# A change to a kernel

A Trainium2 kernel in raw Bass. Each change is traced through the code before it is run; then its result is given, and at the end why.

## The inputs

From the reference program:

~~~python
kernel_name = 'mk_xattn_seq_d2_seqx_r4_f3f353'
~~~

The reference program's inputs, by name, type and shape:

~~~text
x: float32 [8, 100, 512]
ctx_2048: float32 [8, 361, 512]
L0_xattn_w_q: float32 [512, 512]
L0_xattn_w_k: float32 [512, 512]
L0_xattn_w_v: float32 [512, 512]
L0_xattn_w_o: float32 [512, 512]
L0_xattn_alpha: float32 []
L1_xattn_ln1_scale: float32 [512]
L1_xattn_ln1_offset: float32 [512]
L1_xattn_wq1: float32 [512, 2048]
L1_xattn_bq1: float32 [2048]
L1_xattn_wk1: float32 [512, 2048]
L1_xattn_bk1: float32 [2048]
L1_xattn_wv1: float32 [512, 2048]
L1_xattn_bv1: float32 [2048]
L1_xattn_wo1: float32 [2048, 512]
L1_xattn_bo1: float32 [512]
L1_xattn_bias_k1: float32 [1, 1, 16, 128]
L1_xattn_bias_v1: float32 [1, 1, 16, 128]
L1_xattn_ln2_scale: float32 [512]
L1_xattn_ln2_offset: float32 [512]
L1_xattn_wq2: float32 [512, 2048]
L1_xattn_bq2: float32 [2048]
L1_xattn_wk2: float32 [512, 2048]
L1_xattn_bk2: float32 [2048]
L1_xattn_wv2: float32 [512, 2048]
L1_xattn_bv2: float32 [2048]
L1_xattn_wo2: float32 [2048, 512]
L1_xattn_bo2: float32 [512]
L1_xattn_bias_k2: float32 [1, 1, 16, 128]
L1_xattn_bias_v2: float32 [1, 1, 16, 128]
L1_xattn_ln_mlp_scale: float32 [512]
L1_xattn_ln_mlp_offset: float32 [512]
L1_xattn_w_fc1: float32 [512, 2048]
L1_xattn_b_fc1: float32 [2048]
L1_xattn_w_fc2: float32 [2048, 512]
L1_xattn_b_fc2: float32 [512]
~~~

## The kernel

This version passes the check below. Parts that the changes do not touch are left out, as marked.

~~~python
from contextlib import ExitStack
import numpy as np
import concourse.bass as bass
from concourse import mybir
F32 = mybir.dt.float32
F32R = mybir.dt.float32r
ACT = mybir.ActivationFunctionType
ALU = mybir.AluOpType
AX_X = mybir.AxisListType.X
P = 128
B, L, D = 8, 100, 512
S = 361
T = S + 1
H = 16
DC = D // P
HALVES = 2
TURNS = HALVES
NB = B // HALVES
N = NB * L
NQ = N // 2
CH = 121
CHUNKS = [(0, CH), (CH, CH), (2 * CH, T - 2 * CH)]
LAYERS = 2
FB = 16
# ... lines 25 to 31 left out
RING = SLOTS * L
# ... lines 33 to 35 left out
PT_STEP = BLK + 1
# ... lines 37 to 52 left out
PLACES = ["start"] + [(k, b, place) for k, b in STEPS for place in "amb"] + ["last turn", "end"]
KINDS = "qkvo"
def pieces(place):
    return [(word[0], int(word[1:])) for word in PIECES.get(place, "").split()]
ORDER = [piece for place in PLACES for piece in pieces(place)]
W_AT = {piece: i for i, piece in enumerate(ORDER)}
# ... lines 59 to 61 left out
W_LAYER = len(ORDER)
WBUFS = 4
KEYS = 4
# ... lines 65 to 70 left out
STAGES = 2
TURNED = [(k, b, x) for k, b in STEPS for x in range(len(UNITS[k]))]
SCORED = sorted(TURNED, key=lambda at: (at[0], *((at[2], at[1]) if at[0] in LATE and at[1] < 2 else (2, at[1])), at[2]))
T_AT = {at: i for i, at in enumerate(TURNED)}
S_AT = {at: i for i, at in enumerate(SCORED)}
S_LAYER = len(S_AT)
# ... lines 77 to 84 left out
    order, before = products("start"), []
    for k, b in STEPS:
        order += products((k, b, "a")) + products((k, b, "m")) + before + products((k, b, "b"))
        before = attended(k, b)
    return order + products("last turn") + before + products("end")
MADE = made_in_order()
M_AT = {made: i for i, made in enumerate(MADE)}
MBUFS = 5
UNIT_OF = [next(k for k, unit in enumerate(UNITS) if sum(BLOCKS[unit[-1]]) >= (h + 1) * L) for h in range(H)]
def build(nc, xT_d, ctxT_d, ctx_d, l0w_d, alpha_d, head_w_d, cols_d, rows_d, norm_d, mlp_w_d, mlp_b_d, out_d):
    s0_d = nc.dram_tensor("s0_scratch", (H * N,), F32).ap()
    diff_d = nc.dram_tensor("diff_scratch", (LAYERS * H, P), F32).ap()
    dv_d = nc.dram_tensor("dv_scratch", (2, LAYERS * H * P), F32).ap()
    with ExitStack() as ctx:
        def sb(name, shape, dt=F32, stack=ctx):
            return stack.enter_context(nc.sbuf_tensor(name, shape, dt))
        def split(name, shape, stack=ctx):
            return sb(name + "_hi", shape, F32R, stack), sb(name + "_lo", shape, F32R, stack)
        def sem(name):
            return ctx.enter_context(nc.semaphore(name))
# ... lines 105 to 108 left out
        alpha_col = sb("alpha_col", [P, 1])
# ... lines 110 to 113 left out
        mlp_b = sb("mlp_b", [P, FB])
        k_dot = sb("k_dot", [P, LAYERS * H])
        s0_bias = sb("s0_bias", [H, LAYERS])
        w0_hi, w0_lo = split("w0", [P, DC, LAYERS * H])
        s0_cols = sb("s0_cols", [P, len(BLOCKS), NB])
        xT = sb("xT", [P, DC, N])
        h_hi, h_lo = split("h", [P, DC, N])
        c_hi = sb("ctxT_hi", [P, DC, NB * T], F32R)
        r_hi = sb("ctx_rows_hi", [P, NB * 3, D], F32R)
# ... lines 123 to 126 left out
        r_lo = sb("ctx_rows_lo", [P, NB * 3, D], F32R)
# ... lines 128 to 133 left out
        with ExitStack() as single:
            q2_hi, q2_lo = split("q2", [P, DC, N], single)
            with ExitStack() as before_batches:
                l0w = [sb(f"l0w{j}", [P, DC, D], F32, before_batches) for j in range(4)]
            with ExitStack() as batches:
                x1 = sb("x1", [P, DC, N], F32, batches)
                x1_hi, x1_lo = split("x1", [P, DC, N], batches)
# ... lines 141 to 155 stand in the diff
            sb("norm_space", [P, 2 * 9 * NQ], F32, mlp)
            sb("before_g", [P, 2 * N], F32, mlp)
            g_hi, g_lo = split("g", [P, 2, N], mlp)
            mlp_stage2 = sb("mlp_stage2", [P, 2, D], F32, mlp)
            sb("before_w1", [P, NB * RING - 2 * D], F32, mlp)
# ... lines 161 to 166 left out
        with ExitStack() as layer_start:
            s0_rows = sb("s0_rows", [H, N], F32, layer_start)
        pT_hi, pT_lo = split("pT", [P, 3, WIDE])
        prob = sb("prob", [P, 2, T])
        pb3 = sb("pb3", [65, NB, RING], F32R)
# ... lines 172 to 180 stand in the diff
        def sems(names):
            return [sem(n) for n in names.split()]
        const_ready, const0, rows_clear = sems("const_ready const0 rows_clear")
        alpha_ld, cols_ld, mlp_b_ld = sems("alpha_ld cols_ld mlp_b_ld")
        x_ld = [sem(f"x_ld{j}") for j in range(2)]
# ... lines 186 to 188 left out
        l0w_ld = [sem(f"l0w_ld{j}") for j in range(2 * DC)]
        x_hi_s, x_lo_s, ct_hi_s, ct_lo_s, cr_hi_s, cr_lo_s = sems("x_hi_s x_lo_s ct_hi_s ct_lo_s cr_hi_s cr_lo_s")
        lw_mm, lw_hi, lw_lo, lq_mm, lq_hi, lq_lo, lr_mm, lr_hi, lr_done = sems(
# ... lines 192 to 194 left out
        rows_ld, diff_s, diff_out, kw_s, kw_sum, w0_hi_s, w0_s, kdot_s, kdot_done, b0_mm, b0_s = sems(
            "rows_ld diff_s diff_out kw_s kw_sum w0_hi_s w0_s kdot_s kdot_done b0_mm b0_s")
        kb_ld = [sem(f"kb_ld{j}") for j in range(KEYS)]
        norm_ld, n_mean, n_cen, n_sq, n_var, n_sd, n_rstd, n_scaled, n_hi, n_lo = sems(
            "norm_ld n_mean n_cen n_sq n_var n_sd n_rstd n_scaled n_hi n_lo")
        stage_ld = [sem(f"stage_ld{j}") for j in range(STAGES)]
        w_hi_s, stage_free = sems("w_hi_s stage_free")
        s0_mm, s0_row, s0_out, s0_ld = sems("s0_mm s0_row s0_out s0_ld")
        dv_hi_s, dv_lo_s, dv_out = sems("dv_hi_s dv_lo_s dv_out")
# ... lines 204 to 210 left out
        landed = sem("landed")
        def wait(eng, s, count):
            if count > 0:
                eng.wait_ge(s, count)
        def chunk(ap, c):
            return ap[:, c * P:(c + 1) * P]
# ... lines 217 to 232 left out
        def ring_parts(k):
            f0, f1 = BLOCKS[UNITS[k][0]][0], sum(BLOCKS[UNITS[k][-1]])
            turn = min(f1, (f0 // RING + 1) * RING)
# ... lines 236 to 260 left out
        def _(sp):
            def load_ctx_columns(use, b):
                sp.dma_start(c_in[:, :, b * T:(b + 1) * T], ctxT_d[use % TURNS * NB + b]).then_inc(ct_ld[b], 16)
            def load_ctx_rows(use, b):
                rows = ctx_d[use % TURNS * NB + b].rearrange("(t p) d -> p t d", p=CH)
                sp.dma_start(r_in[0:CH, 3 * b:3 * b + 3, :], rows).then_inc(cr_ld[b], 16)
            def load_stage(use, src):
                sp.dma_start(stage[use % STAGES][:, :], src).then_inc(stage_ld[use % STAGES], 16)
            def load_key_weights(i):
# ... lines 270 to 315 stand in the diff
                elif ph > 0:
                    sp.wait_ge(y_mm, ph * R_LAYER)
                else:
                    sp.wait_ge(rows_clear, 2)
                    sp.wait_ge(dv_out, 32)
                at = ((ph % LAYERS) * H + 2 * pair) * P
                for row, part in ((0, 0), (32, 0), (64, 1)):
                    sp.dma_start(dv3[row:row + 1, pair % 2, :].bitcast(F32), dv_d[part:part + 1, at:at + 2 * P])\
                      .then_inc(dv_ld[pair % 2], 16)
            for half in range(HALVES):
                for l in range(LAYERS):
# ... lines 327 to 333 stand in the diff
                    sp.dma_start(s0_d.rearrange("(h n) -> h n", n=N), s0_rows[:, :]).then_inc(s0_out, 16)
                    sp.wait_ge(s0_out, ph * 16 + 16)
                    whole = len(BLOCKS) - 1
                    rows0 = s0_d[0:whole * BLK * NB].rearrange("(j p b) -> p j b", p=BLK, b=NB)
                    rows1 = s0_d[whole * BLK * NB:H * N].rearrange("(p b) -> p b", b=NB)
# ... lines 339 to 348 left out
                for fb in range(FB):
# ... lines 350 to 353 left out
                    elif fb == 2:
                        sp.wait_ge(y_mm, (ph + 1) * R_LAYER)
                        if half + 1 < HALVES:
                            sp.dma_start(x_next[:, :, :], out_d[1]).then_inc(xn_ld, 16)
# ... lines 358 to 370 left out
        def _(pool):
            def copy(out, in_):
                return nc.gpsimd.tensor_tensor(out, in_, zero_col[0:in_.shape[0], :].broadcast_to(tuple(in_.shape)), ALU.add)
# ... lines 374 to 378 left out
            def ctx_rows_lo(use, b):
                at = slice(3 * b, 3 * b + 3)
                pool.wait_ge(cr_hi_s, use * NB + b + 1)
                nc.gpsimd.tensor_tensor(r_lo[0:CH, at, :], r_in[0:CH, at, :], r_hi[0:CH, at, :].bitcast(F32),
                                        ALU.subtract).then_inc(cr_lo_s, 1)
            def key_diff():
                pool.wait_ge(rows_ld, 16)
                nc.gpsimd.tensor_tensor(diff[:, :, :], rows_both[:, :, 1, :], rows_both[:, :, 0, :], ALU.subtract)\
                  .then_inc(diff_s, 1)
                pool.wait_ge(diff_s, 1)
                copy(dv_hi[:, :], diff[:, 1, :]).then_inc(dv_hi_s, 1)
                pool.wait_ge(dv_hi_s, 1)
                nc.gpsimd.tensor_tensor(dv_lo[:, :], diff[:, 1, :], dv_hi[:, :].bitcast(F32), ALU.subtract)\
                  .then_inc(dv_lo_s, 1)
                pool.wait_ge(cols_ld, 16)
                nc.gpsimd.tensor_tensor(k_dot[:, :], cols[:, BIAS_K, :], cols[:, BK, :], ALU.subtract).then_inc(kdot_s, 1)
# ... lines 395 to 403 stand in the diff
                held = stage[use % STAGES][:, :]
                hi, lo = w_hi[i % WBUFS][:, :], w_lo[i % WBUFS][:, :]
                pool.wait_ge(stage_ld[use % STAGES], use // STAGES * 16 + 16)
                if i >= WBUFS:
                    user = ORDER[i - WBUFS]
# ... lines 409 to 412 left out
                copy(hi, held).then_inc(w_hi_s, 1)
                pool.wait_ge(w_hi_s, ph * W_LAYER + i + 1)
                nc.gpsimd.tensor_tensor(lo, held, hi.bitcast(F32), ALU.subtract).then_inc(stage_free, 1)
            keys = iter(range(LAYERS * H))
            def some_key_weights(count):
                for _ in range(count):
                    key_weights(next(keys))
            key_diff()
# ... lines 421 to 445 stand in the diff
                            nc.gpsimd.memset(pb3[:, :, :].bitcast(F32), 0.0).then_inc(rows_clear, 1)
                        split_weights(ph, i)
# ... lines 448 to 468 left out
        def _(pe):
# ... lines 470 to 473 left out
            def product_of_norm(out, a_h, a_l, j, n):
# ... lines 475 to 478 left out
                for c in range(DC):
                    pe.wait_ge(n_lo, n_chunks(j, n, c))
                    mm = pe.matmul(out, a_h(c), h_lo[:, c, piece(n)], start=False, stop=(c == DC - 1))
                return mm
            def product(out, a_h, a_l, x_hi, x_lo):
                for c in range(DC):
                    mm = mm3(out, a_h(c), a_l(c), x_hi(c), x_lo(c), start=(c == 0), stop=(c == DC - 1))
                return mm
            def key_bias():
                pe.wait_ge(kdot_done, 1)
                pe.wait_ge(lu_copied, TURNS * NB)
                for l in range(LAYERS):
# ... lines 491 to 504 stand in the diff
                    for m in range(DC):
                        product(bank[m][:, 0:N], lambda c: chunk(qk_hi[:, c, :], m), lambda c: chunk(qk_lo[:, c, :], m),
                                lambda c: h_hi[:, c, :], lambda c: h_lo[:, c, :]).then_inc(lq_mm, 1)
                def queries1(m):
                    n, out = later_out(0, 0, m)
                    pe.wait_ge(x_lo_s, 2)
                    wait(pe, lr_done, n - 2)
                    product(out, lambda c: chunk(qk_hi[:, c, :], m), lambda c: chunk(qk_lo[:, c, :], m),
                            lambda c: x1_hi[:, c, :], lambda c: x1_lo[:, c, :]).then_inc(lr_mm, 1)
                def outputs(turn, m):
                    n, out = later_out(1, turn, m)
                    u_hi, u_lo = attended(turn)
                    pe.wait_ge(lu_lo, turn * NB + NB)
                    pe.wait_ge(lr_done, n - 2)
                    product(out, lambda c: chunk(vo_hi[:, c, :], m), lambda c: chunk(vo_lo[:, c, :], m),
                            lambda c: u_hi[:, c, :], lambda c: u_lo[:, c, :]).then_inc(lr_mm, 1)
                def scores0(g):
                    turn, b = divmod(g, NB)
                    pe.wait_ge(ct_lo_s, g + 1)
# ... lines 524 to 534 stand in the diff
                    mm.then_inc(lp_mm, 1)
                def attend0(g):
# ... lines 537 to 542 stand in the diff
                                 r_hi[0:rows, 3 * b + t, :], r_lo[0:rows, 3 * b + t, :], start=(t == 0), stop=(t == 2))
                    mm.then_inc(lu_mm, 1)
                def turned(g):
                    pe.wait_ge(lu_copied, g + 1)
                    wait(pe, lu_lo, g)
# ... lines 548 to 579 stand in the diff
                    outputs(1, m)
            def mean_sums(j, x, added):
                for c in range(DC):
                    added(c)
                    for n in range(2):
                        mm = pe.matmul(mean_of(j, n), mean_w[:, :], x[:, c, piece(n)], start=(c == 0), stop=(c == DC - 1))
                        if c == DC - 1:
                            mm.then_inc(n_mean, 1)
# ... lines 588 to 590 left out
            def square_sums(j):
# ... lines 592 to 595 left out
                for n in range(2):
                    for c in range(DC):
                        pe.wait_ge(n_sq, n_chunks(j, n, c))
                        mm = pe.matmul(var_of(j, n), mean_w[:, :], sq[:, n, c, :], start=(c == 0), stop=(c == DC - 1))
                    mm.then_inc(n_var, 1)
            def layer(half, l):
                ph = half * LAYERS + l
                j = norm_at(half, l)
                if j != BETWEEN:
                    if ph == 0:
                        mean_sums(j, xT, lambda c: pe.wait_ge(lr_done, 2 * DC + max(c, 1) + 1))
                    else:
                        mean_sums(j, xT, lambda c: pe.wait_ge(y_done, (ph - 1) * R_LAYER + R_AT["o", H - 1] + c + 1))
                    square_sums(j)
                    keep_busy(BUSY_AT_ROOTS)
                def free_bank(kind, n):
                    at = M_AT[kind, n] - MBUFS
# ... lines 613 to 618 left out
                    return made_bank(kind, n)
                def output(kind, h, m=0):
                    return free_bank("y", R_AT[kind, h] + m)[:, 0:N]
                def weights(kind, h):
                    i = W_AT[kind, h]
# ... lines 624 to 631 stand in the diff
                    product_of_norm(bank[PT_BANK][0:H, piece(n)], lambda c: w0_hi[:, c, first],
                                    lambda c: w0_lo[:, c, first], j, n).then_inc(s0_mm, 1)
                def first_queries(h, n):
                    hi, lo = weights("q", h)
                    done = product_of_norm(output("q", h)[:, piece(n)], lambda c: chunk(hi, c), lambda c: chunk(lo, c), j, n)
# ... lines 637 to 642 left out
                def through_keys(h):
# ... lines 644 to 646 left out
                    for m in range(DC):
                        mm3(output("k", h, m), chunk(hi, m), chunk(lo, m), q_hi, q_lo).then_inc(y_mm, 1)
                def values(h):
                    k = UNIT_OF[h]
                    last = ph * U_LAYER + U_AT[k, NB - 1]
                    pe.wait_ge(pb_hi, ph * len(STEPS) + STEPS.index((k, NB - 1)) + 1)
                    pe.wait_ge(pb_lo, ph * len(STEPS) + STEPS.index((k, NB - 1)) + 1)
# ... lines 654 to 682 left out
                def turn_probs(k, b, x):
# ... lines 684 to 686 left out
                    turn = ph * S_LAYER + T_AT[k, b, x]
# ... lines 688 to 690 left out
                    for t, (t0, t_rows) in enumerate(CHUNKS):
                        mm = pe.transpose(bank[PT_BANK][0:t_rows, t * PT_STEP:t * PT_STEP + rows],
# ... lines 693 to 801 left out
        def _(act):
            def copy(out, in_):
                return nc.scalar.activation(out, in_, ACT.Copy)
            def ctx_columns_hi(use, b):
                ctx_b = slice(b * T, (b + 1) * T)
                act.wait_ge(ct_ld[b], use * 16 + 16)
                copy(c_hi[:, :, ctx_b], c_in[:, :, ctx_b]).then_inc(ct_hi_s, 1)
            def ctx_rows_hi(use, b):
                at = slice(3 * b, 3 * b + 3)
                act.wait_ge(cr_ld[b], use * 16 + 16)
                copy(r_hi[0:CH, at, :], r_in[0:CH, at, :]).then_inc(cr_hi_s, 1)
            def single_head():
# ... lines 814 to 817 left out
                def weights_hi(j):
                    for g in range(j * DC, j * DC + DC):
                        act.wait_ge(lw_mm, g + 1)
                        copy((qk_hi, vo_hi)[j][:, g % DC, :], bank[g]).then_inc(lw_hi, 1)
                def queries0_hi(m):
                    act.wait_ge(lq_mm, m + 1)
                    copy(q2_hi[:, m, :], bank[m][:, 0:N]).then_inc(lq_hi, 1)
                def queries1_hi(m):
                    n, out = later_out(0, 0, m)
                    act.wait_ge(lr_mm, n + 1)
                    copy(q2_hi[:, m, :], out).then_inc(lr_hi, 1)
                def exp0(g):
                    act.wait_ge(ls_neg, g + 1)
                    wait(act, lp_mm, g - 1)
                    st = stats[0:L, g % 2, :]
                    nc.scalar.activation(prob0[0:L, g % 2, 1:T], bank[4 + g % 2][0:L, 1:T], ACT.Exp, bias=st[:, 1:2],
                                         scale=FULL_SCALE, accum_out=st[:, 2:3]).then_inc(ls_exp, 1)
                def probs0_hi(g):
                    act.wait_ge(lp_mm, g + 1)
                    wait(act, lu_mm, g - 1)
                    copy(p0_hi[0:CH, g % 2, :, :].rearrange("p t q -> p (t q)"), bank[6][0:CH, 0:3 * L]).then_inc(lp_hi, 1)
                def rows_of(g):
                    act.wait_ge(lu_mm, g + 1)
                    wait(act, lt_mm, g - 1)
                    copy(u_rows[0:L, g % 2, :], bank[7][0:L, :]).then_inc(lu_copied, 1)
                def turned_hi(g):
# ... lines 844 to 896 stand in the diff
                nc.scalar.activation(unused[:, at:at + 1], eps_col[:, :], function)
            def norm_squares(j, n):
# ... lines 899 to 1084 left out
        def _(dve):
            sub = ALU.subtract
            def low(out, value, hi):
                return nc.vector.tensor_tensor(out, value, hi.bitcast(F32), sub)
# ... lines 1089 to 1094 left out
            def ctx_columns_lo(use, b):
                dve.wait_ge(ct_hi_s, use * NB + b + 1)
                ctx_b = slice(b * T, (b + 1) * T)
# ... lines 1098 to 1109 stand in the diff
                        dve.wait_ge(lw_hi, g + 1)
                        low((qk_lo, vo_lo)[j][:, g % DC, :], bank[g], (qk_hi, vo_hi)[j][:, g % DC, :]).then_inc(lw_lo, 1)
                def queries0_lo(m):
                    dve.wait_ge(lq_hi, m + 1)
                    low(q2_lo[:, m, :], bank[m][:, 0:N], q2_hi[:, m, :]).then_inc(lq_lo, 1)
                def queries1_lo(m):
                    n, out = later_out(0, 0, m)
                    dve.wait_ge(lr_hi, n + 1)
                    low(q2_lo[:, m, :], out, q2_hi[:, m, :]).then_inc(lr_done, 1)
                def maxima0(g):
                    st = stats[0:L, g % 2, :]
                    dve.wait_ge(ls_mm, g + 1)
                    nc.vector.reduce_max(st[:, 0:1], bank[4 + g % 2][0:L, 1:T], AX_X).then_inc(ls_max, 1)
                    dve.wait_ge(ls_max, g + 1)
                    nc.vector.tensor_scalar(st[:, 1:2], st[:, 0:1], -FULL_SCALE, None, ALU.mult).then_inc(ls_neg, 1)
                def normalise0(g):
                    st = stats[0:L, g % 2, :]
                    p = prob0[0:L, g % 2, 1:T]
                    dve.wait_ge(ls_exp, g + 1)
                    nc.vector.reciprocal(st[:, 3:4], st[:, 2:3]).then_inc(ls_rcp, 1)
                    dve.wait_ge(ls_rcp, g + 1)
                    nc.vector.tensor_scalar(p, p, st[:, 3:4], None, ALU.mult).then_inc(ls_norm, 1)
                def probs0_lo(g):
                    dve.wait_ge(lp_hi, g + 1)
                    low(p0_lo[0:CH, g % 2, :, :].rearrange("p t q -> p (t q)"), bank[6][0:CH, 0:3 * L],
                        p0_hi[0:CH, g % 2, :, :].rearrange("p t q -> p (t q)")).then_inc(lp_lo, 1)
                def turned_lo(g):
                    u_hi, u_lo = attended(g // NB)
                    dve.wait_ge(lu_hi, g + 1)
                    low(u_lo[:, :, batch(g % NB)], bank[0][:, 0:DC * L].rearrange("p (m q) -> p m q", q=L),
                        u_hi[:, :, batch(g % NB)]).then_inc(lu_lo, 1)
# ... lines 1141 to 1215 stand in the diff
                    nc.vector.tensor_tensor(cen[:, n, c, :], x[:, c, piece(n)], mean_of(j, n), sub).then_inc(n_cen, 1)
            def norm_invert(j, n):
# ... lines 1218 to 1229 left out
                               norm_p[:, j % (LAYERS + 1), c, OFFSET_COL:OFFSET_COL + 1], h_hi[:, c, piece(n)])\
                        .then_inc(n_lo, 1)
# ... lines 1232 to 1237 stand in the diff
                    norm_lo(j, n)
            def add(out, value, x, l, m, first):
                if first:
                    bias = norm_p[:, l, m, RES_COL:RES_COL + 1]
                    return nc.vector.scalar_tensor_tensor(out=out, in0=value, scalar=bias, in1=x, op0=ALU.add, op1=ALU.add)
                return nc.vector.tensor_tensor(out, value, x, ALU.add)
            def layer(half, l):
# ... lines 1245 to 1250 stand in the diff
                def hi_made(kind, h, m=0):
                    at = W_AT[kind, h]
                    dve.wait_ge(y_hi, ph * (R_LAYER - H * DC) + sum(OUTPUTS[x] for x, _ in ORDER[:at] if x != "o") + m + 1)
                def bias_of(kind, h):
# ... lines 1255 to 1296 left out
                def probs_lo(k, b, x):
# ... lines 1298 to 1300 left out
                    turned = bank[PT_BANK][0:CH, 0:3 * PT_STEP].rearrange("p (t q) -> p t q", q=PT_STEP)[:, :, 0:rows]
# ... lines 1302 to 1322 left out
                for k, b in STEPS:
# ... lines 1324 to 1346 left out
                    else:
                        maxima(k, b, 0)
# ... lines 1349 to 1354 stand in the diff
                            first_rows_lo(*before)
                        normalise(k, b, 1)
                        if before is not None:
# ... lines 1358 to 1464 left out
~~~

## The check

Each version is built for the chip and then run in the instruction-level simulator with its race detector on. The run must end, and the outputs must be finite and agree with the reference within bounds. A version can fail by a data race, a semaphore race, a deadlock, NaN or inf, wrong values, a read of memory that it has not written, or a refusal by the build. The simulator fills memory that was never written with NaN and refuses most reads of bytes that still belong to an earlier tile.

## Change 1, to the kernel above

~~~diff
--- before.py
+++ after.py
@@ -141,15 +141,18 @@
                 p0_hi, p0_lo = split("p0", [P, 2, 3, L], batches)
                 u_rows = sb("u_rows", [P, 2, D], F32, batches)
                 prob0 = sb("prob0", [P, 2, T], F32, batches)
-                w0 = sb("w0", [P, DC, LAYERS * H], F32, batches)
             sb("l0w_space", [P, 4 * DC * D], F32, single)
+            with ExitStack() as after_queries:
+                x0_out = sb("x0_out", [P, DC, N], F32, after_queries)
             qk_hi, qk_lo = split("w_qk", [P, DC, D], single)
             vo_hi, vo_lo = split("w_vo", [P, DC, D], single)
-            rows_both = sb("rows_both", [LAYERS * H, 2, 2, P], F32, single)
-            diff = sb("diff", [LAYERS * H, 2, P], F32, single)
-            dv_hi, dv_lo = split("dv", [LAYERS * H, P], single)
+            with ExitStack() as bias_rows:
+                rows_both = sb("rows_both", [LAYERS * H, 2, 2, P], F32, bias_rows)
+                diff = sb("diff", [LAYERS * H, 2, P], F32, bias_rows)
+                dv_hi, dv_lo = split("dv", [LAYERS * H, P], bias_rows)
+            kw = [sb(f"kw{j}", [P, DC, P], F32, single) for j in range(2)]
             kb = sb("kb", [P, KEYS, P], F32, single)
-            kw = sb("kw", [P, 2, DC, P], F32, single)
+            kw += [sb(f"kw{j}", [P, DC, P], F32, single) for j in range(2, 4)]
         with ExitStack() as mlp:
             x_next = sb("x_next", [P, DC, N], F32, mlp)
             sb("before_norm_too", [P, DC * (RING - N)], F32, mlp)
@@ -172,9 +175,11 @@
         dv3 = sb("dv3", [65, 2, 2 * P], F32R)
         aside_hi, aside_lo = split("aside", [P, N])
         with ExitStack() as before_layers:
+            sb("before_keys", [P, 4 * D], F32, before_layers)
             key_stage = sb("key_stage", [P, KEYS, D], F32, before_layers)
         w_hi, w_lo = zip(*[split(f"wbuf{j}", [P, D]) for j in range(WBUFS)])
         stage = [sb(f"stage{j}", [P, D]) for j in range(STAGES)]
+        w0 = sb("w0", [P, DC, LAYERS * H])
         psum = ctx.enter_context(nc.psum_tensor("psum", [P, 8, 512], F32))
         bank = [psum[:, j, :] for j in range(8)]
         S_BANK, PT_BANK, M_BANK = 0, 2, 3
@@ -270,46 +275,51 @@
                 wait(sp, kw_s, i - KEYS + 1)
                 sp.dma_start(kb[:, i % KEYS, :], diff_d[i].partition_broadcast(P)).then_inc(kb_ld[i % KEYS], 16)
                 sp.dma_start(key_stage[:, i % KEYS, :], head_w_d[i * 4 + KINDS.index("q")]).then_inc(kb_ld[i % KEYS], 16)
+            def load_weights(ph, i):
+                kind, h = ORDER[i]
+                wait(sp, stage_free, ph * W_LAYER + i - STAGES + 1)
+                load_stage(ph * W_LAYER + i, head_w_d[((ph % LAYERS) * H + h) * 4 + KINDS.index(kind)])
+            keys = iter(range(LAYERS * H))
+            def some_key_weights(count):
+                for _ in range(count):
+                    load_key_weights(next(keys))
+            sp.dma_start(rows_both[:, :, :, :], rows_d).then_inc(rows_ld, 16)
+            sp.wait_ge(l0w_ld[0], 32)
             sp.dma_start(xT[:, :, :], xT_d[0]).then_inc(x_ld[0], 16)
             load_ctx_columns(0, 0)
-            load_ctx_rows(0, 0)
-            sp.dma_start(rows_both[:, :, :, :], rows_d).then_inc(rows_ld, 16)
+            sp.wait_ge(diff_s, 1)
+            sp.dma_start(diff_d, diff[:, 0, :]).then_inc(diff_out, 16)
             sp.dma_start(cols[:, :, :], cols_d).then_inc(cols_ld, 16)
             sp.dma_start(norm_p[:, :, :, :], norm_d.rearrange("l p c k -> p l c k")).then_inc(norm_ld, 16)
-            for b in range(1, NB):
-                load_ctx_columns(0, b)
-                load_ctx_rows(0, b)
-            sp.wait_ge(diff_s, 1)
-            sp.dma_start(diff_d, diff[:, 0, :]).then_inc(diff_out, 16)
+            load_ctx_rows(0, 0)
+            load_ctx_columns(0, 1)
+            load_ctx_rows(0, 1)
+            load_ctx_columns(0, 2)
+            load_ctx_rows(0, 2)
+            load_ctx_columns(0, 3)
+            sp.wait_ge(lw_mm, DC)
+            sp.dma_start(x1[:, :, :], xT_d[1]).then_inc(x_ld[1], 16)
+            load_ctx_rows(0, 3)
+            sp.dma_start(alpha_col[:, :], alpha_d.partition_broadcast(P)).then_inc(alpha_ld, 16)
+            sp.dma_start(mlp_b[:, :], mlp_b_d).then_inc(mlp_b_ld, 16)
             sp.wait_ge(dv_lo_s, 1)
             sp.dma_start(dv_d[0].rearrange("(h k) -> h k", k=P), dv_hi[:, :].bitcast(F32)).then_inc(dv_out, 16)
             sp.dma_start(dv_d[1].rearrange("(h k) -> h k", k=P), dv_lo[:, :].bitcast(F32)).then_inc(dv_out, 16)
             sp.wait_ge(diff_out, 16)
-            for i in range(4):
-                load_key_weights(i)
-            sp.wait_ge(lw_mm, 8)
-            sp.dma_start(x1[:, :, :], xT_d[1]).then_inc(x_ld[1], 16)
-            sp.dma_start(alpha_col[:, :], alpha_d.partition_broadcast(P)).then_inc(alpha_ld, 16)
-            sp.dma_start(mlp_b[:, :], mlp_b_d).then_inc(mlp_b_ld, 16)
-            for i in range(4, 8):
-                load_key_weights(i)
+            some_key_weights(KEYS)
             for b in range(NB):
                 sp.wait_ge(ls_mm, b + 1)
                 load_ctx_columns(1, b)
+            for b in range(NB):
                 sp.wait_ge(lu_mm, b + 1)
                 load_ctx_rows(1, b)
-                load_key_weights(8 + 2 * b)
-                load_key_weights(9 + 2 * b)
-            for i in range(16, 25):
-                load_key_weights(i)
+                some_key_weights((2, 2, 1, 3)[b])
+            some_key_weights(12)
             sp.wait_ge(lr_done, 2 * DC)
-            sp.dma_start(out_d[1], xT[:, :, :]).then_inc(landed, 16)
-            for i in range(25, LAYERS * H):
-                load_key_weights(i)
-            def load_weights(ph, i):
-                kind, h = ORDER[i]
-                wait(sp, stage_free, ph * W_LAYER + i - STAGES + 1)
-                load_stage(ph * W_LAYER + i, head_w_d[((ph % LAYERS) * H + h) * 4 + KINDS.index(kind)])
+            sp.dma_start(out_d[1], x0_out[:, :, :]).then_inc(landed, 16)
+            for i in range(2):
+                load_weights(0, i)
+            some_key_weights(LAYERS * H - KEYS - 20)
             def load_bias_rows(ph, pair):
                 if pair >= 2:
                     sp.wait_ge(y_mm, ph * R_LAYER + R_AT["v", 2 * pair - 3] + 1)
@@ -327,7 +337,7 @@
                     ph = half * LAYERS + l
                     early = WBUFS + STAGES
                     if ph == 0:
-                        for i in range(early):
+                        for i in range(2, early):
                             load_weights(ph, i)
                     sp.wait_ge(s0_row, ph + 1)
                     wait(sp, s_col, ph * S_LAYER)
@@ -395,9 +405,12 @@
                 pool.wait_ge(kdot_s, 1)
                 nc.gpsimd.tensor_tensor(k_dot[:, :], k_dot[:, :], cols[:, BQ, :], ALU.mult).then_inc(kdot_done, 1)
             def key_weights(i):
+                if i == 0:
+                    pool.wait_ge(diff_out, 16)
+                    pool.wait_ge(dv_out, 32)
                 pool.wait_ge(kb_ld[i % KEYS], i // KEYS * 32 + 32)
-                wait(pool, kw_sum, i - 1)
-                nc.gpsimd.tensor_tensor(kw[:, i % 2, :, :], key_stage[:, i % KEYS, :].rearrange("p (c k) -> p c k", k=P),
+                wait(pool, kw_sum, i - len(kw) + 1)
+                nc.gpsimd.tensor_tensor(kw[i % len(kw)][:, :, :], key_stage[:, i % KEYS, :].rearrange("p (c k) -> p c k", k=P),
                                         kb[:, i % KEYS, :].unsqueeze(1).broadcast_to((P, DC, P)), ALU.mult).then_inc(kw_s, 1)
             def split_weights(ph, i):
                 use = ph * W_LAYER + i
@@ -421,25 +434,29 @@
             ctx_rows_lo(0, 0)
             ctx_rows_lo(0, 1)
             ctx_rows_lo(0, 2)
+            some_key_weights(1)
+            ctx_rows_lo(0, 3)
+            some_key_weights(3)
+            ctx_rows_lo(1, 0)
             some_key_weights(2)
-            ctx_rows_lo(0, 3)
-            some_key_weights(6)
-            ctx_rows_lo(1, 0)
-            some_key_weights(4)
             ctx_rows_lo(1, 1)
-            some_key_weights(3)
+            some_key_weights(2)
             ctx_rows_lo(1, 2)
-            some_key_weights(3)
+            some_key_weights(1)
             ctx_rows_lo(1, 3)
-            some_key_weights(LAYERS * H - 18)
+            some_key_weights(14)
+            split_weights(0, 0)
+            split_weights(0, 1)
+            some_key_weights(LAYERS * H - 23)
             for half in range(HALVES):
                 for l in range(LAYERS):
                     ph = half * LAYERS + l
-                    for i in range(W_LAYER):
+                    for i in range(2 if ph == 0 else 0, W_LAYER):
+                        if ph == 0 and i == 2:
+                            pool.wait_ge(kw_sum, LAYERS * H)
                         if norm_at(half, l) == BETWEEN and i == STAGES:
                             pool.wait_ge(n_lo, n_chunks(BETWEEN, 0, DC - 1))
                         if ph == 0 and i == WBUFS - 1:
-                            pool.wait_ge(w0_s, LAYERS)
                             pool.wait_ge(dv_out, 32)
                             pool.wait_ge(lr_mm, 3 * DC)
                             nc.gpsimd.memset(dv3[:, :, :].bitcast(F32), 0.0).then_inc(rows_clear, 1)
@@ -491,14 +508,13 @@
                     mm = pe.matmul(bank[7][0:H, l:l + 1], k_dot[:, l * H:(l + 1) * H], mean_w[:, 0:1])
                 mm.then_inc(b0_mm, 1)
             def single_head():
-                for j in range(2):
-                    for c in range(DC):
-                        pe.wait_ge(l0w_ld[j * DC + c], 32)
-                        for g in range(DC):
-                            mm = pe.matmul(bank[j * DC + g], chunk(l0w[2 * j][:, c, :], g), l0w[2 * j + 1][:, c, :],
-                                           start=(c == 0), stop=(c == DC - 1))
-                            if c == DC - 1:
-                                mm.then_inc(lw_mm, 1)
+                def weights(j, c):
+                    pe.wait_ge(l0w_ld[j * DC + c], 32)
+                    for g in range(DC):
+                        mm = pe.matmul(bank[j * DC + g], chunk(l0w[2 * j][:, c, :], g), l0w[2 * j + 1][:, c, :],
+                                       start=(c == 0), stop=(c == DC - 1))
+                        if c == DC - 1:
+                            mm.then_inc(lw_mm, 1)
                 def queries0():
                     pe.wait_ge(x_lo_s, 1)
                     pe.wait_ge(lw_lo, DC)
@@ -524,11 +540,15 @@
                     if turn == 1:
                         pe.wait_ge(lr_done, DC)
                     wait(pe, ls_exp, g - 1)
+                    if g < 2:
+                        pe.wait_ge(lw_lo, DC + g + 1)
                     ctx_b = slice(b * T, (b + 1) * T)
                     product(bank[4 + g % 2][0:L, 0:T], lambda c: q2_hi[:, c, batch(b)], lambda c: q2_lo[:, c, batch(b)],
                             lambda c: c_hi[:, c, ctx_b], lambda c: c_lo[:, c, ctx_b]).then_inc(ls_mm, 1)
                 def turn_probs0(g):
                     pe.wait_ge(ls_norm, g + 1)
+                    if g == 0:
+                        pe.wait_ge(lw_lo, DC + 3)
                     wait(pe, lp_lo, g)
                     for t, (t0, rows) in enumerate(CHUNKS):
                         mm = pe.transpose(bank[6][0:rows, t * L:(t + 1) * L], prob0[0:L, g % 2, t0:t0 + rows], ident[0:L, 0:L])
@@ -537,6 +557,8 @@
                     b = g % NB
                     pe.wait_ge(lp_lo, g + 1)
                     pe.wait_ge(cr_lo_s, g + 1)
+                    if g == 0:
+                        pe.wait_ge(lw_lo, 2 * DC)
                     wait(pe, lu_copied, g)
                     for t, (_, rows) in enumerate(CHUNKS):
                         mm = mm3(bank[7][0:L, :], p0_hi[0:rows, g % 2, t, :], p0_lo[0:rows, g % 2, t, :],
@@ -548,32 +570,53 @@
                     for m in range(DC):
                         mm = pe.transpose(bank[0][:, m * L:(m + 1) * L], chunk(u_rows[0:L, g % 2, :], m), ident[0:L, 0:L])
                     mm.then_inc(lt_mm, 1)
+                for c in range(DC):
+                    weights(0, c)
+                for c in range(DC - 1):
+                    weights(1, c)
                 queries0()
-                pe.wait_ge(lw_lo, 8)
+                weights(1, DC - 1)
                 pe.wait_ge(lq_lo, DC)
                 pe.wait_ge(const_ready, 3)
                 scores0(0)
                 scores0(1)
-                for g in range(TURNS * NB):
-                    turn, b = divmod(g, NB)
-                    turn_probs0(g)
-                    if b < 2:
-                        scores0(g + 2)
-                    elif turn == 0:
-                        queries1(b - 2)
-                    else:
-                        outputs(0, b)
-                    if b > 0:
-                        turned(g - 1)
-                    attend0(g)
-                    if g == 3:
-                        queries1(2)
-                        turned(g)
-                        queries1(3)
-                        outputs(0, 0)
-                        scores0(4)
-                        outputs(0, 1)
-                        scores0(5)
+                scores0(2)
+                turn_probs0(0)
+                scores0(3)
+                attend0(0)
+                turn_probs0(1)
+                queries1(0)
+                turned(0)
+                queries1(1)
+                attend0(1)
+                turn_probs0(2)
+                queries1(2)
+                turned(1)
+                attend0(2)
+                turn_probs0(3)
+                queries1(3)
+                turned(2)
+                attend0(3)
+                scores0(4)
+                turned(3)
+                scores0(5)
+                outputs(0, 0)
+                turn_probs0(4)
+                outputs(0, 1)
+                attend0(4)
+                turn_probs0(5)
+                scores0(6)
+                turned(4)
+                attend0(5)
+                scores0(7)
+                turned(5)
+                turn_probs0(6)
+                outputs(0, 2)
+                attend0(6)
+                turn_probs0(7)
+                turned(6)
+                outputs(0, 3)
+                attend0(7)
                 turned(7)
                 key_bias()
                 for m in range(DC):
@@ -624,8 +667,8 @@
                     pe.wait_ge(stage_free, ph * W_LAYER + i + 1)
                     return w_hi[i % WBUFS], w_lo[i % WBUFS]
                 def bias_scores(n):
-                    if ph == 0:
-                        pe.wait_ge(w0_s, LAYERS)
+                    if ph < LAYERS:
+                        pe.wait_ge(w0_s, ph + 1)
                     if j == BETWEEN:
                         pe.wait_ge(m_add, (half * FB - 1) * DC + 1)
                     first = slice(l * H, (l + 1) * H)
@@ -844,53 +887,69 @@
                     act.wait_ge(lt_mm, g + 1)
                     copy(attended(g // NB)[0][:, :, batch(g % NB)], bank[0][:, 0:DC * L].rearrange("p (m q) -> p m q", q=L))\
                         .then_inc(lu_hi, 1)
+                def x1_hi_parts():
+                    act.wait_ge(x_ld[1], 16)
+                    copy(x1_hi[:, :, :], x1[:, :, :]).then_inc(x_hi_s, 1)
                 act.wait_ge(x_ld[0], 16)
                 copy(h_hi[:, :, :], xT[:, :, :]).then_inc(x_hi_s, 1)
                 ctx_columns_hi(0, 0)
+                weights_hi(0)
                 ctx_rows_hi(0, 0)
                 ctx_columns_hi(0, 1)
-                weights_hi(0)
+                queries0_hi(0)
                 ctx_rows_hi(0, 1)
+                queries0_hi(1)
+                queries0_hi(2)
                 ctx_columns_hi(0, 2)
+                queries0_hi(3)
                 weights_hi(1)
-                queries0_hi(0)
                 ctx_rows_hi(0, 2)
-                queries0_hi(1)
                 ctx_columns_hi(0, 3)
-                queries0_hi(2)
-                queries0_hi(3)
+                exp0(0)
+                x1_hi_parts()
+                exp0(1)
+                probs0_hi(0)
                 ctx_rows_hi(0, 3)
-                exp0(0)
-                exp0(1)
-                for g in range(TURNS * NB):
-                    turn, b = divmod(g, NB)
-                    probs0_hi(g)
-                    if g == 0:
-                        act.wait_ge(x_ld[1], 16)
-                        copy(x1_hi[:, :, :], x1[:, :, :]).then_inc(x_hi_s, 1)
-                    if b < 2:
-                        exp0(g + 2)
-                    elif turn == 0:
-                        queries1_hi(b - 2)
-                    if b > 0:
-                        turned_hi(g - 1)
-                    rows_of(g)
-                    if g == 2:
-                        ctx_columns_hi(1, 0)
-                        ctx_rows_hi(1, 0)
-                    if g == 3:
-                        queries1_hi(2)
-                        turned_hi(g)
-                        ctx_columns_hi(1, 1)
-                        queries1_hi(3)
-                        ctx_rows_hi(1, 1)
-                        exp0(4)
-                        ctx_columns_hi(1, 2)
-                        exp0(5)
-                        ctx_columns_hi(1, 3)
-                        ctx_rows_hi(1, 2)
-                    if g == 4:
-                        ctx_rows_hi(1, 3)
+                exp0(2)
+                rows_of(0)
+                probs0_hi(1)
+                exp0(3)
+                turned_hi(0)
+                queries1_hi(0)
+                ctx_columns_hi(1, 0)
+                queries1_hi(1)
+                rows_of(1)
+                probs0_hi(2)
+                ctx_columns_hi(1, 1)
+                queries1_hi(2)
+                turned_hi(1)
+                rows_of(2)
+                probs0_hi(3)
+                ctx_rows_hi(1, 0)
+                queries1_hi(3)
+                turned_hi(2)
+                ctx_columns_hi(1, 2)
+                rows_of(3)
+                ctx_rows_hi(1, 1)
+                turned_hi(3)
+                exp0(4)
+                ctx_rows_hi(1, 2)
+                exp0(5)
+                probs0_hi(4)
+                ctx_columns_hi(1, 3)
+                rows_of(4)
+                probs0_hi(5)
+                ctx_rows_hi(1, 3)
+                turned_hi(4)
+                exp0(6)
+                rows_of(5)
+                turned_hi(5)
+                probs0_hi(6)
+                exp0(7)
+                rows_of(6)
+                probs0_hi(7)
+                turned_hi(6)
+                rows_of(7)
                 turned_hi(7)
             def load_table(function):
                 at = (ACT.Exp, ACT.Gelu, ACT.Sqrt).index(function)
@@ -1098,12 +1157,17 @@
                 low(c_lo[:, :, ctx_b], c_in[:, :, ctx_b], c_hi[:, :, ctx_b]).then_inc(ct_lo_s, 1)
             def key_sums(i):
                 dve.wait_ge(kw_s, i + 1)
-                nc.vector.tensor_reduce(w0[:, :, i], kw[:, i % 2, :, :], AX_X, ALU.add).then_inc(kw_sum, 1)
-            def key_parts():
-                dve.wait_ge(kw_sum, LAYERS * H)
-                nc.vector.tensor_copy(w0_hi[:, :, :], w0[:, :, :]).then_inc(w0_hi_s, 1)
-                dve.wait_ge(w0_hi_s, 1)
-                low(w0_lo[:, :, :], w0[:, :, :], w0_hi[:, :, :]).then_inc(w0_s, LAYERS)
+                nc.vector.tensor_reduce(w0[:, :, i], kw[i % len(kw)][:, :, :], AX_X, ALU.add).then_inc(kw_sum, 1)
+            keys = iter(range(LAYERS * H))
+            def some_key_sums(count):
+                for _ in range(count):
+                    key_sums(next(keys))
+            def key_parts(l):
+                at = slice(l * H, (l + 1) * H)
+                dve.wait_ge(kw_sum, (l + 1) * H)
+                nc.vector.tensor_copy(w0_hi[:, :, at], w0[:, :, at]).then_inc(w0_hi_s, 1)
+                dve.wait_ge(w0_hi_s, l + 1)
+                low(w0_lo[:, :, at], w0[:, :, at], w0_hi[:, :, at]).then_inc(w0_s, 1)
             def single_head():
                 def weights_lo(j):
                     for g in range(j * DC, j * DC + DC):
@@ -1141,75 +1205,81 @@
                 def residual(turn, m):
                     n, out = later_out(1, turn, m)
                     dve.wait_ge(lr_mm, n + 1)
-                    nc.vector.scalar_tensor_tensor(out=xT[:, m, :], in0=out, scalar=alpha_col[:, 0:1],
+                    nc.vector.scalar_tensor_tensor(out=(x0_out, xT)[turn][:, m, :], in0=out, scalar=alpha_col[:, 0:1],
                                                    in1=(xT, x1)[turn][:, m, :], op0=ALU.mult, op1=ALU.add)\
                         .then_inc(lr_done, 1)
-                keys = iter(range(LAYERS * H))
-                def some_key_sums(count):
-                    for _ in range(count):
-                        key_sums(next(keys))
                 dve.wait_ge(x_hi_s, 1)
                 low(h_lo[:, :, :], xT[:, :, :], h_hi[:, :, :]).then_inc(x_lo_s, 1)
                 ctx_columns_lo(0, 0)
+                weights_lo(0)
                 ctx_columns_lo(0, 1)
-                weights_lo(0)
-                ctx_columns_lo(0, 2)
-                weights_lo(1)
                 queries0_lo(0)
                 queries0_lo(1)
+                queries0_lo(2)
+                ctx_columns_lo(0, 2)
+                queries0_lo(3)
+                weights_lo(1)
+                nc.vector.memset(prob0[:, :, 0:1], 0.0)
                 ctx_columns_lo(0, 3)
-                queries0_lo(2)
-                queries0_lo(3)
-                dve.wait_ge(lw_mm, 8)
-                nc.vector.memset(prob0[:, :, 0:1], 0.0)
                 maxima0(0)
                 normalise0(0)
                 maxima0(1)
-                for g in range(TURNS * NB):
-                    turn, b = divmod(g, NB)
-                    if b < 2:
-                        normalise0(g + 1)
-                    probs0_lo(g)
-                    if g == 0:
-                        dve.wait_ge(x_hi_s, 2)
-                        low(x1_lo[:, :, :], x1[:, :, :], x1_hi[:, :, :]).then_inc(x_lo_s, 1)
-                    if b < 2:
-                        maxima0(g + 2)
-                        if b == 1:
-                            normalise0(g + 2)
-                    elif turn == 0:
-                        queries1_lo(b - 2)
-                    else:
-                        residual(0, b)
-                    if b > 0:
-                        turned_lo(g - 1)
-                    if g < 3:
-                        some_key_sums((2, 3, 3)[g])
-                    if g == 2:
-                        ctx_columns_lo(1, 0)
-                    if g == 3:
-                        queries1_lo(2)
-                        turned_lo(g)
-                        ctx_columns_lo(1, 1)
-                        queries1_lo(3)
-                        dve.wait_ge(alpha_ld, 16)
-                        some_key_sums(3)
-                        residual(0, 0)
-                        maxima0(4)
-                        normalise0(4)
-                        residual(0, 1)
-                        ctx_columns_lo(1, 2)
-                        maxima0(5)
-                        ctx_columns_lo(1, 3)
-                        some_key_sums(2)
-                    if 3 < g < 7:
-                        some_key_sums(4)
+                dve.wait_ge(x_hi_s, 2)
+                low(x1_lo[:, :, :], x1[:, :, :], x1_hi[:, :, :]).then_inc(x_lo_s, 1)
+                normalise0(1)
+                probs0_lo(0)
+                maxima0(2)
+                normalise0(2)
+                maxima0(3)
+                some_key_sums(1)
+                probs0_lo(1)
+                normalise0(3)
+                turned_lo(0)
+                queries1_lo(0)
+                ctx_columns_lo(1, 0)
+                queries1_lo(1)
+                some_key_sums(1)
+                probs0_lo(2)
+                ctx_columns_lo(1, 1)
+                turned_lo(1)
+                queries1_lo(2)
+                probs0_lo(3)
+                queries1_lo(3)
+                turned_lo(2)
+                some_key_sums(2)
+                ctx_columns_lo(1, 2)
+                turned_lo(3)
+                maxima0(4)
+                normalise0(4)
+                maxima0(5)
+                probs0_lo(4)
+                normalise0(5)
+                dve.wait_ge(alpha_ld, 16)
+                residual(0, 0)
+                some_key_sums(1)
+                residual(0, 1)
+                ctx_columns_lo(1, 3)
+                probs0_lo(5)
+                maxima0(6)
+                turned_lo(4)
+                normalise0(6)
+                some_key_sums(3)
+                maxima0(7)
+                turned_lo(5)
+                probs0_lo(6)
+                normalise0(7)
+                some_key_sums(2)
+                residual(0, 2)
+                turned_lo(6)
+                probs0_lo(7)
+                some_key_sums(3)
+                residual(0, 3)
+                some_key_sums(3)
                 turned_lo(7)
-                dve.wait_ge(landed, 16)
+                key_parts(0)
                 for m in range(DC):
-                    some_key_sums((2, 2, 2, 1)[m])
+                    some_key_sums((2, 1, 1, 0)[m])
                     residual(1, m)
-                key_parts()
             def norm_centre(j, x, n):
                 dve.wait_ge(n_mean, n_pieces(j, n))
                 for c in range(DC):
@@ -1232,6 +1302,8 @@
             def norm_dve(j):
                 norm_centre(j, xT, 0)
                 norm_centre(j, xT, 1)
+                if j == 0:
+                    some_key_sums(4)
                 for n in range(2):
                     norm_invert(j, n)
                     norm_scale(j, n)
@@ -1245,6 +1317,8 @@
                 ph = half * LAYERS + l
                 if norm_at(half, l) != BETWEEN:
                     norm_dve(norm_at(half, l))
+                if ph == 0:
+                    some_key_sums(LAYERS * H - 24)
                 def made(kind, h, m=0):
                     n = R_AT[kind, h] + m
                     return columns(made_bank("y", n)[:, 0:N])
@@ -1349,6 +1423,8 @@
                         if before is not None:
                             probs_lo(*last)
                         normalise(k, b, 0)
+                        if ph == 0 and before is None:
+                            key_parts(1)
                         run_pieces((k, b, "a"))
                         maxima(k, b, 1)
                         if before is not None:
~~~

### Trace

1. Hunks in order.
- Allocation: `w0` leaves `batches` and goes after `stage`. `x0_out` sits over `w_qk`. `rows_both`, `diff` and `dv` share bytes with `kw[0]` and `kw[1]`. `kw` becomes four tensors, and `key_stage` moves up by 4*D floats.
- SP: loads are reordered, `x1` waits for `lw_mm` DC, and `out_d[1]` is stored from `x0_out`. Two weight loads precede the last key loads, and the layer loop starts at 2.
- Pool: `key_weights` waits for `diff_out` and `dv_out`, its counts change, splits 0 and 1 come early, and a `kw_sum` wait replaces `w0_s`.
- PE: weights are interleaved with `queries0`, per-bank `lw_lo` waits appear, the batch loop is written out, and `w0_s` is waited per layer.
- ACT: the loop is written out.
- DVE: the loop is written out, `key_parts(l)` is per layer, `residual(0, m)` writes `x0_out`, sums continue into layer 0, and `dve.wait_ge(landed, 16)` is removed.

2. Bytes of the bias rows. `rows_both` is 2048 per partition, `diff` 1024, and the two `dv` parts 512 each: 4096. `kw[0]` and `kw[1]` are 2048 each, so `kw[0]` covers `rows_both` and `kw[1]` covers the rest. Could a product overwrite a row still being stored? At i = 0 Pool waits for `diff_out` 16 and `dv_out` 32, so both stores have finished; Pool's own reads are covered by `diff_s` and `dv_lo_s`, which gate those stores. `kb` and the last two `kw` take 2048 + 4096, so the total for `single` is unchanged. `w0` adds 512 bytes outside it.

3. The `l0w` space. Each matrix is 8192 bytes. `x1` takes 0..6400, `x1_hi` up to 12800, `x1_lo` up to 19200 (into `l0w[2]`), p0 up to 24000, `u_rows` up to 28096, `prob0` up to 30992. The `x1` load touches only `l0w[0]`, whose last reader is the fourth `lw_mm` increment, so `lw_mm` DC suffices. ACT reaches `x1_hi_parts` after `weights_hi(1)`, hence `lw_mm` 8. DVE reaches `memset(prob0...)` and the `x1_lo` write after `weights_lo(1)`, hence `lw_hi` 8. Those writers are ordered.

4. PSUM of the weights. Banks 4 to 7 accumulate across `queries0`, which uses banks 0 to 3; different banks keep separate written bits. `queries0` waits for `lw_lo` 4. Scores 0 and 1 wait for `lw_lo` 5 and 6 (banks 4, 5), `turn_probs0(0)` for 7 (bank 6), and `attend0(0)` for 8 (bank 7). Each count matches its bank.

5. First trips of the batches. `scores0(2)` needs `ls_exp` 1, from `exp0(0)`. `turn_probs0(0)` needs `ls_norm` 1. `scores0(3)` needs `ls_exp` 2, and `exp0(1)` needs `ls_neg` 2 from `maxima0(1)`, which precedes DVE's wait for `x_hi_s` 2. ACT raises that before `exp0(1)`. No cycle. The prob slot is protected by `lp_mm` g-1, and stats by `ls_exp` g-1 through scores.

6. Middle trip. `queries1_hi(0)` overwrites `q2_hi`; PE issues `scores0(3)` before `queries1(0)`, and the Trainium skill says matmuls complete in program order, so `lr_mm` 1 covers those reads. `scores0(4)` needs `lr_done` 4, given by `queries1_lo(3)`, and `ct_lo_s` 5, given by `ctx_columns_lo(1, 0)`. Both precede it on DVE. `turned(3)` needs `lu_lo` 3, given by `turned_lo(2)`.

7. Key ring counts. DVE sums before `key_parts(0)`: 1+1+2+1+3+2+3+3 = 16, exactly its wait. Then 4, 4 and 8 make 32. Pool makes 1+3+2+2+1+14 = 23, then 9. SP loads 4+8+12 = 24, then 8. Could the waits close a ring? Load 23 needs `kw_s` 20, product 19 needs `kw_sum` 16, and DVE gives 16 before its residual(1, m). Product 8 needs `kw_sum` 5, given after `residual(0, 0)`. Sums 21 to 24 need product 23, which follows splits 0 and 1; SP issues their loads after `lr_done` 8. It drains.

8. `key_stage`. Offset 8192 bytes puts it over wbuf 2 and 3; splits 0 and 1 write wbuf 0 and 1. Split 2 comes after `pool.wait_ge(kw_sum, LAYERS*H)`. `key_parts(1)` writes columns 16..31 of `w0_hi` while layer 0 reads 0..15, and layer 1 waits for `w0_s` 2. Whether layer buffers over `kw` are filled during the last eight products depends on lines left out.

9. `x0_out` writes. It lies inside `w_qk_hi` (6400 of 8192 bytes). `residual(0, 0)` waits for `lr_mm` 5; `outputs(0, 0)` follows `queries1(3)` on PE, so the last qk read is complete. SP stores it after `lr_done` 8 = four query parts plus four residuals, so the source is written.

10. The removed wait. The old DVE line `dve.wait_ge(landed, 16)` stood before `residual(1, m)`. It protected xT from being overwritten during the store, a need that `x0_out` removes. Did it do anything else? SP later issues `sp.dma_start(x_next[:, :, :], out_d[1])`, which reads the same DRAM bytes. Formerly landed, then DVE residual, then `lr_done`, then the norm and `y_mm`, ordered the store before `sp.wait_ge(y_mm, (ph + 1) * R_LAYER)`. Now the store only increments `landed`; no printed instruction waits for it before that read.

11. Could a wait on another DMA cover the store? The stage and key loads issued after it on SP have their own semaphores, `stage_ld` and `kb_ld`. The Trainium skill says two DMAs on the same engine or queue are not ordered: a reader must wait for the first DMA's completion semaphore. A strongly ordered semaphore write speaks for its own SDMA engine only. The kernel waits explicitly elsewhere: `s0_out` before reading `s0_d`, `dv_out` before `dv_d`, `diff_out` before `diff_d`. So `out_d[1]` alone has an unordered write and read.

12. The same store reads `x0_out` in SBUF, in the space that the later `mlp` stack reuses. Writes placed over it would also have to be ordered after that read; exact offsets depend on RING and lines left out. Lines around the `x_next` load are partly left out, so a `landed` wait there cannot be excluded, though the old DVE wait made one unnecessary.

13. Weighing. Banks, `kw`, `l0w` and counts close with named lines, and no deadlock shows. The uncovered access is the `x_next` load of `out_d[1]` against its store, since the removed `landed` wait carried that order. It is an ordering fault on every schedule by the detector's view, even though the data would land long before. The forecast is a data race.

Verdict before the run: it fails with a data race (chance of passing: 32 in 100).

### Result

The version passed the check.

## Why change 1 passed

A near version failed with a data race:

~~~text
RaceCondition: Single-core race (core 0)
READ(kw2) without proper synchronization with prior op WRITE(wbuf1_hi) which is Pool instruction #47, but this READ is only synchronized with Pool instructions through #44.
Prior Instruction I-1046 :  PL TensorTensor wait:S[stage_ld1]>=16 out=[dt.float32r@wbuf1_hi_set:[[512, 128], [1, 512]]] in=[dt.float32@stage1_set:[[512, 128], [1, 512]], dt.float32@zero_col_set:[[1, 128], [0, 512]]] op=AluOpType.add  update:S[w_hi_s]++1
Current Instruction I-20870 : DVE TensorReduce wait:S[kw_s]>=23 out=[dt.float32@w0_set+22:[[128, 128], [32, 4]]] in=[dt.float32@kw2_set:[[512, 128], [128, 4], [1, 128]]] op=AluOpType.add axis=AxisListType.X  update:S[kw_sum]++1
~~~

From that version to this one:

~~~diff
--- before.py
+++ after.py
@@ -147,9 +147,11 @@
             qk_hi, qk_lo = split("w_qk", [P, DC, D], single)
             vo_hi, vo_lo = split("w_vo", [P, DC, D], single)
-            rows_both = sb("rows_both", [LAYERS * H, 2, 2, P], F32, single)
-            diff = sb("diff", [LAYERS * H, 2, P], F32, single)
-            dv_hi, dv_lo = split("dv", [LAYERS * H, P], single)
+            with ExitStack() as bias_rows:
+                rows_both = sb("rows_both", [LAYERS * H, 2, 2, P], F32, bias_rows)
+                diff = sb("diff", [LAYERS * H, 2, P], F32, bias_rows)
+                dv_hi, dv_lo = split("dv", [LAYERS * H, P], bias_rows)
+            kw = [sb(f"kw{j}", [P, DC, P], F32, single) for j in range(2)]
             kb = sb("kb", [P, KEYS, P], F32, single)
-            kw = [sb(f"kw{j}", [P, DC, P], F32, single) for j in range(2)]
+            kw += [sb(f"kw{j}", [P, DC, P], F32, single) for j in range(2, 4)]
         with ExitStack() as mlp:
             x_next = sb("x_next", [P, DC, N], F32, mlp)
@@ -174,6 +176,5 @@
         aside_hi, aside_lo = split("aside", [P, N])
         with ExitStack() as before_layers:
-            sb("before_keys", [P, 2 * D], F32, before_layers)
-            kw += [sb(f"kw{j}", [P, DC, P], F32, before_layers) for j in range(2, 4)]
+            sb("before_keys", [P, 4 * D], F32, before_layers)
             key_stage = sb("key_stage", [P, KEYS, D], F32, before_layers)
         w_hi, w_lo = zip(*[split(f"wbuf{j}", [P, D]) for j in range(WBUFS)])
@@ -405,4 +406,7 @@
                 nc.gpsimd.tensor_tensor(k_dot[:, :], k_dot[:, :], cols[:, BQ, :], ALU.mult).then_inc(kdot_done, 1)
             def key_weights(i):
+                if i == 0:
+                    pool.wait_ge(diff_out, 16)
+                    pool.wait_ge(dv_out, 32)
                 pool.wait_ge(kb_ld[i % KEYS], i // KEYS * 32 + 32)
                 wait(pool, kw_sum, i - len(kw) + 1)
~~~

The place most likely to break was the storage of the products that outlive the early splits. Pool makes products 0 to 22, then runs `split_weights(0, 0)` and `split_weights(0, 1)`; DVE may read product 22 later.

In the near version `kw2` stood in `before_layers` after `before_keys` of 2*D floats. That is 4096 bytes, the size of wbuf0's two parts, so `kw2` shared bytes with `wbuf1_hi`. Sum 22 reads `kw[22 % 4]`, which is `kw2`, after `kw_s` 23. That orders it after Pool #44 only, while split 1's copy is Pool #47. The message names exactly this pair.

Here `kw += [... range(2, 4)]` stands in `single`, and `before_keys` is 4*D, so the first 8192 bytes hold nothing live. `key_stage` keeps its place over wbuf2 and wbuf3, whose first split follows `pool.wait_ge(kw_sum, LAYERS * H)`.

The move puts `kw[0]` and `kw[1]` over the bias rows. `pool.wait_ge(diff_out, 16)` and `pool.wait_ge(dv_out, 32)` at `i == 0` guard that; `diff_out` was also waited by SP before the key loads, `dv_out` was not. A version without them is not run. The rule, that a read must be ordered against every writer of its bytes, comes from the message.

The trace in hindsight. Steps 11 and 13 went wrong. Step 10 said, correctly of the printed lines, "no printed instruction waits for it before that read"; step 11 made that "an unordered write and read" and step 13 "an ordering fault on every schedule", although step 12 had said that a `landed` wait there cannot be excluded. Lines between the `for fb` loop's head and the `x_next` load are marked as left out, so printed absence could not carry certainty.

What the printed code did show is the job of the removed wait: it stood before `residual(1, m)`, which overwrites `xT`, then the store's source; `x0_out` takes that over. No wait on `landed` that orders the store before the `x_next` load is printed. The skill's rule that one queue does not order a DMA's read after an earlier DMA's write stands; the pass does not settle it for the chip.

No second fault was flagged. Steps 2 and 8 had the deciding offsets right, including wbuf0 and wbuf1 lying clear of `key_stage`, but did not join them: the late reads of `kw[2]` were never set against splits 0 and 1. The counts of step 7 recount correctly.

To carry over. When writes into a reused region are moved earlier, add up the byte offsets of every tensor there and check which reads on other engines may still be pending. A removed wait is a finding only if the lines in which another could stand are printed.
